# A change to a kernel

A Trainium2 kernel in raw Bass. Each change is traced through the code before it is run; then its result is given, and at the end why.

## The inputs

The reference program's inputs, by name, type and shape:

~~~text
L0_attn_x: float32 [8, 512, 256]
L0_attn_W_q: float32 [256, 256]
L0_attn_W_k: float32 [256, 256]
L0_attn_W_v: float32 [256, 256]
L0_attn_W_o: float32 [256, 256]
L0_ffn_gate_w: float32 [16, 256]
L0_ffn_gate_bias: float32 [16]
L0_ffn_Wg: float32 [16, 128, 256]
L0_ffn_Wu: float32 [16, 128, 256]
L0_ffn_Wd: float32 [16, 256, 128]
L0_ffn_Ws_g: float32 [256, 256]
L0_ffn_Ws_u: float32 [256, 256]
L0_ffn_Ws_d: float32 [256, 256]
~~~

## The kernel

This version passes the check below. Parts that the changes do not touch are left out, as marked.

~~~python
import numpy as np
import concourse.bass as bass
from concourse import mybir
from contextlib import ExitStack
B, T, D = 8, 512, 256
P = 128
NT = T // P
KD = D // P
H, DH = 16, 16
HALF = DH // 2
QUADS, PAIRS = H // 4, H // 2
E, FI, TOPK, NG = 16, 128, 4, 4
EPG = E // NG
SHARED = 2
UNITS = SHARED + E
EPS = 1e-5
ROUTE_SCALE = 2.5
SCALE = DH ** -0.5
MASKED = -1e38
BIG = 1e30
Q_PART = [0, 0, 0, 1, 1, 2]
K_PART = [0, 1, 2, 0, 1, 0]
SLOTS = len(Q_PART)
ROWS = SLOTS * DH
MROWS = ROWS + 3
C_QKV = 0
C_O = C_QKV + KD * 3 * D
C_SG = C_O + KD * D
C_SU = C_SG + KD * D
C_SD = C_SU + KD * D
C_GATE = C_SD + KD * D
C_ALL = C_GATE + KD * E
EXP_COLS = KD * FI * 2 + D
N_S = PAIRS * NT
N_ST = QUADS * NT * 2
N_AV = QUADS * NT
N_STACK = 2 * 2 * SLOTS
def attention_plan():
    plan = [("S", 0, qb) for qb in range(NT)] + [("S", 1, qb) for qb in range(NT)]
# ... lines 40 to 54 left out
                plan.append(("MT", q + 1))
        if q == 1:
            plan.append(("XT",))
    plan += [("AV", QUADS - 1, NT - 1), ("OT", QUADS - 1)]
    return plan
PLAN = attention_plan()
def block_kernel(nc, x, w_small, w_exp, rope, ties, bias, out):
    fp32, fp32r, bf16 = mybir.dt.float32, mybir.dt.float32r, mybir.dt.bfloat16
    ALU, ACT, AX = mybir.AluOpType, mybir.ActivationFunctionType, mybir.AxisListType
    ctx = ExitStack()
    with ctx:
        def sb(name, shape, dt=fp32):
            return ctx.enter_context(nc.sbuf_tensor(name, shape, dt))
        def sem(name):
            return ctx.enter_context(nc.semaphore(name))
        part_dram = nc.dram_tensor("part_scratch", (4, P, 3, T), bf16, kind="Internal").ap()
        cw_dram = nc.dram_tensor("cw_scratch", (E, T), fp32, kind="Internal").ap()
        w_hi = sb("w_hi", [P, C_ALL], fp32r)
        w_lo = sb("w_lo", [P, C_ALL], fp32r)
        w_raw = sb("w_raw", [P, E * EXP_COLS])
        gu_hi = sb("gu_hi", [P, 2, 2 * KD * FI], fp32r)
        gu_lo = sb("gu_lo", [P, 2, 2 * KD * FI], fp32r)
        dn_hi = sb("dn_hi", [P, 3, D], fp32r)
        dn_lo = sb("dn_lo", [P, 3, D], fp32r)
        rope_t = sb("rope_t", [P, 2, T])
        tie_t = sb("tie_t", [P, E * E + NG * NG])
        bias_t = sb("bias_t", [P, NT * E])
        ident = sb("ident", [P, P])
        ident_b = sb("ident_b", [P, P], bf16)
        mask_f = sb("mask_f", [P, P])
        mask_b = sb("mask_b", [P, P], bf16)
        minus_half = sb("minus_half", [P, NT])
        x_ln = sb("x_ln", [P, NT, D])
# ... lines 88 to 91 left out
        rstd1 = sb("rstd1", [P, NT])
        xt_hi = sb("xt_hi", [P, KD, T], fp32r)
        xt_lo = sb("xt_lo", [P, KD, T], fp32r)
        rot = sb("rot", [P, 4, T])
        part = sb("part", [P, 2, 2, 3, T], bf16)
        q_st = sb("q_st", [P, H, T], bf16)
        k_st = sb("k_st", [P, H, T], bf16)
        v_sb = sb("v_sb", [P, NT, H, 32])
        nmax = sb("nmax", [P, NT, H])
        mres = sb("mres", [P, 2, NT, 4])
        mpart = sb("mpart", [P, NT, 3, 4], bf16)
        mrow = sb("mrow", [12, T], bf16)
        prob = sb("prob", [P, 2, 4, T])
        o_t = sb("o_t", [P, T])
        rden = sb("rden", [P, NT, 4])
        ht_hi = sb("ht_hi", [P, KD, T], fp32r)
        ht_lo = sb("ht_lo", [P, KD, T], fp32r)
# ... lines 109 to 129 left out
        ring = [ctx.enter_context(nc.psum_tensor(f"ring{i}", [P, 2, T], fp32)) for i in range(4)]
        O_BANK, M_BANK = ring[3][:, 0, :], ring[3][:, 1, :]
# ... lines 132 to 135 left out
        s_pool0 = sem("pool_constants")
        s_dve0 = sem("dve_constants")
        s_whi = sem("weights_high")
        s_wlo = sem("weights_low")
# ... lines 140 to 151 left out
        s_rot = sem("rotary_products")
        s_sum = sem("rotary_sums")
        s_phi = sem("part_high")
        s_pres = sem("part_residual")
        s_pmid = sem("part_middle")
        s_plo = sem("part_low")
        s_pout = [sem(f"parts_stored{n}") for n in range(4)]
        s_stack = sem("stacked")
# ... lines 160 to 165 left out
        s_ST = sem("scores_transposed")
# ... lines 167 to 190 left out
        s_cwrow = sem("gates_rows")
        s_cwout = sem("gates_stored")
        s_cwb = [sem(f"gates_broadcast{i}") for i in range(4)]
        s_whs = sem("expert_high")
        s_wls = sem("expert_low")
        s_gu = sem("gate_up")
        s_silu = sem("silu")
        s_t = sem("silu_times_up")
# ... lines 199 to 201 left out
        s_d = sem("down")
# ... lines 203 to 207 left out
        def at(b, per_seq, n):
            return b * per_seq + n
        def seq(b):
            return bass.ds(b, 1) if not isinstance(b, int) else slice(b, b + 1)
        block = ctx.enter_context(nc.Block())
        @block.sync
        def _(sp):
            sp.dma_start(stage, w_small).then_inc(s_small, 16)
            def load_x(b, first=False):
                if not first:
                    sp.wait_ge(s_xnT, b)
                sp.dma_start(x_ln[:, :, :], x[seq(b)].rearrange("a (t p) d -> p (a t) d", p=P)).then_inc(s_x, 16)
            def load_x1(b):
                sp.dma_start(x1[:, :, :], x[seq(b)].rearrange("a (t p) d -> p (a t) d", p=P)).then_inc(s_x1in, 16)
            def stack(b, first=False):
                if first:
                    sp.wait_ge(s_wlo, 1)
                else:
                    sp.wait_ge(s_ST, b * N_ST)
                for n in range(4):
                    sp.wait_ge(s_plo, at(b, 4, n + 1))
                    sp.dma_start(part_dram[n], part[:, n // 2, n % 2, :, :]).then_inc(s_pout[n], 16)
                for n in range(4):
                    dst, parts = ((q_st, Q_PART), (k_st, K_PART))[n // 2]
                    sp.wait_ge(s_pout[n], at(b, 16, 16))
                    for s in range(SLOTS):
                        r = s * DH + (n % 2) * HALF
                        by_pair = part_dram[n, :, parts[s], :].rearrange("(h j) t -> j h t", j=HALF)
                        sp.dma_start(dst[r:r + HALF, :, :], by_pair).then_inc(s_stack, 16)
            def attend(b):
                for q in range(QUADS):
                    sp.wait_ge(s_mrow, at(b, QUADS, q + 1))
                    sp.dma_start(q_st[ROWS:MROWS, 4 * q:4 * q + 4, :],
                                 mrow[:, :]).then_inc(s_mdma, 16)
            def ffn(b, last=False):
                sp.wait_ge(s_cwrow, at(b, 1, 1))
                sp.dma_start(cw_dram, cw_t[:, :]).then_inc(s_cwout, 16)
                sp.wait_ge(s_cwout, at(b, 16, 16))
                for e in range(E):
                    if e >= 4:
                        sp.wait_ge(s_a, at(b, E, e - 3))
                    sp.dma_start(cwb[:, e % 4, :], cw_dram[e:e + 1, :].to_broadcast([P, T])).then_inc(s_cwb[e % 4], 16)
                sp.wait_ge(s_fln, at(b, FLN, FLN))
                sp.dma_start(out[seq(b)].rearrange("a (t p) d -> p (a t) d", p=P), xn2[:, :, :]).then_inc(s_out, 16)
                sp.wait_ge(s_out, at(b, 16, 16))
            load_x(0, first=True)
            sp.dma_start(rope_t[:, :, :], rope).then_inc(s_const, 16)
            sp.dma_start(tie_t[:, :], ties).then_inc(s_const, 16)
            sp.dma_start(bias_t[:, :], bias).then_inc(s_const, 16)
            load_x1(0)
            for e in range(0, E, 4):
                sp.dma_start(w_raw[:, e * EXP_COLS:(e + 4) * EXP_COLS], w_exp[:, e * EXP_COLS:(e + 4) * EXP_COLS]
                             ).then_inc(s_wexp, 16)
            stack(0, first=True)
            with sp.Fori(0, B - 1) as i:
                load_x(i + 1)
                attend(i)
                stack(i + 1)
                ffn(i)
                load_x1(i + 1)
            attend(B - 1)
            ffn(B - 1, last=True)
        @block.gpsimd
        def _(pool):
            pool.memset(ident[:, :], 0.0).then_inc(s_pool0, 1)
            pool.memset(mask_f[:, :], 0.0).then_inc(s_pool0, 1)
            pool.memset(minus_half[:, :], -0.5).then_inc(s_pool0, 1)
            pool.memset(v_sb[:, :, :, :], 0.0).then_inc(s_pool0, 1)
            pool.memset(k_st[:, :, :], 1.0).then_inc(s_pool0, 1)
            pool.wait_ge(s_pool0, 5)
            pool.affine_select(out=ident[:, :], in_=ident[:, :], compare_op=ALU.not_equal, fill=1.0,
                               base=0, pattern=[[-1, P]], channel_multiplier=1).then_inc(s_pool0, 1)
            pool.affine_select(out=mask_f[:, :], in_=mask_f[:, :], compare_op=ALU.is_ge, fill=MASKED,
                               base=0, pattern=[[-1, P]], channel_multiplier=1).then_inc(s_pool0, 1)
            pool.memset(v_sb[:, :, :, DH:DH + 1], 1.0).then_inc(s_pool0, 1)
            def norm(b):
                pool.wait_ge(s_stat1, at(b, N_STAT, N_STAT))
                pool.tensor_tensor(rstd1[:, :], ve1[:, :], minus_half[:, :], ALU.pow).then_inc(s_pow1, 1)
            def project(b):
                for qk in range(2):
                    pool.wait_ge(s_rot, at(b, 8, 4 * qk + 4))
                    pool.tensor_tensor(rot[:, 0, :], rot[:, 0, :], rot[:, 1, :], ALU.subtract).then_inc(s_sum, 1)
                    pool.tensor_tensor(rot[:, 2, :], rot[:, 2, :], rot[:, 3, :], ALU.add).then_inc(s_sum, 1)
            def attend(b):
                for u in range(N_AV):
                    pool.wait_ge(s_exp, at(b, N_ST, 2 * u + 2))
                    pool.sem_inc(s_seen_pool, 1)
                    diag = prob[:, u % 2, :, 0:P]
                    pool.affine_select(out=diag, in_=diag, compare_op=ALU.is_ge, fill=0.0, base=0,
                                       pattern=[[0, 4], [1, P]], channel_multiplier=-1).then_inc(s_tri, 1)
                for n in range(2):
                    pool.wait_ge(s_lnv, at(b, 2, n + 1))
                    pool.tensor_tensor(rstd2[:, :], ve2[:, :], minus_half[:, :], ALU.pow).then_inc(s_lnr, 1)
            def ffn(b):
                for u in range(SHARED, UNITS):
                    e = u - SHARED
                    pool.wait_ge(s_whs, at(b, E, e + 1))
                    raw = w_raw[:, e * EXP_COLS:(e + 1) * EXP_COLS]
                    gu = 2 * KD * FI
                    pool.tensor_tensor(gu_lo[:, u % 2, :], raw[:, 0:gu], gu_hi[:, u % 2, :], ALU.subtract)
                    pool.tensor_tensor(dn_lo[:, u % 3, :], raw[:, gu:], dn_hi[:, u % 3, :],
                                       ALU.subtract).then_inc(s_wls, 1)
                pool.wait_ge(s_fv, at(b, 1, 1))
                pool.tensor_tensor(rstd2[:, :], ve2[:, :], minus_half[:, :], ALU.pow).then_inc(s_fr, 1)
            norm(0)
            project(0)
            with pool.Fori(0, B - 1) as i:
                norm(i + 1)
                attend(i)
                project(i + 1)
                ffn(i)
            attend(B - 1)
            ffn(B - 1)
        @block.vector
        def _(dve):
            dve.wait_ge(s_pool0, 8)
            dve.tensor_copy(ident_b[:, :], ident[:, :]).then_inc(s_dve0, 1)
            dve.tensor_copy(mask_b[:, :], mask_f[:, :]).then_inc(s_dve0, 1)
            dve.wait_ge(s_whi, 1)
            dve.tensor_tensor(w_lo[:, :], stage, w_hi[:, :], ALU.subtract).then_inc(s_wlo, 1)
            def norm(b, first=False):
                dve.wait_ge(s_x, at(b, 16, 16))
                for t in range(NT):
                    dve.bn_stats(st1[:, t, :], x_ln[:, t, :]).then_inc(s_stat1, 1)
                for t in range(NT):
                    dve.wait_ge(s_stat1, at(b, N_STAT, t + 1))
                    dve.sem_inc(s_seen_dve, 1)
                    dve.bn_aggr(mv1[:, t, :], st1[:, t, :]).then_inc(s_stat1, 1)
                dve.wait_ge(s_stat1, at(b, N_STAT, 2 * NT))
                dve.tensor_scalar(ve1[:, :], mv1[:, :, 1], EPS, None, ALU.add).then_inc(s_stat1, 1)
                dve.wait_ge(s_pow1, at(b, 1, 1))
                for t in range(NT):
                    dve.tensor_scalar(xn[:, t, :], x_ln[:, t, :], mv1[:, t, 0:1], rstd1[:, t:t + 1],
                                      ALU.subtract, ALU.mult).then_inc(s_xn, 1)
            def xt_low(b, slot):
                dve.wait_ge(s_xthi, at(b, 1, 1))
                dve.tensor_tensor(xt_lo[:, :, :], slot[:, :, :], xt_hi[:, :, :], ALU.subtract).then_inc(s_xtlo, 1)
            def project(b, first=False):
                if first:
                    dve.wait_ge(s_const, 48)
                else:
                    dve.wait_ge(s_stack, b * N_STACK * 16)
                cos, sin = rope_t[:, 0, :], rope_t[:, 1, :]
                for qk in range(2):
                    dve.wait_ge(s_qk, at(b, 2, qk + 1))
                    if qk:
                        dve.wait_ge(s_plo, at(b, 4, 2))
                    even, odd = ring[1 + qk][:, 0, :], ring[1 + qk][:, 1, :]
                    for n, (src, tab) in enumerate(((even, cos), (odd, sin), (even, sin), (odd, cos))):
                        dve.tensor_tensor(rot[:, n, :], src, tab, ALU.mult).then_inc(s_rot, 1)
                    for eo in range(2):
                        n, full = 2 * qk + eo, rot[:, 2 * eo, :]
                        dve.wait_ge(s_phi, at(b, 4, n + 1))
                        dve.tensor_tensor(rot[:, 2 * eo + 1, :], full, part[:, qk, eo, 0, :],
                                          ALU.subtract).then_inc(s_pres, 1)
                        dve.wait_ge(s_pmid, at(b, 4, n + 1))
                        dve.tensor_tensor(part[:, qk, eo, 2, :], rot[:, 2 * eo + 1, :], part[:, qk, eo, 1, :],
                                          ALU.subtract).then_inc(s_plo, 1)
            def row_max(b, n_s, slot, pair, qb):
                dve.wait_ge(s_S, at(b, N_S, n_s + 1))
                n = (qb + 1) * P
                dve.tensor_reduce(nmax[:, qb, 2 * pair:2 * pair + 2], slot[:, :, 0:n], AX.X, ALU.max,
                                  negate=True).then_inc(s_max, 1)
            def split_max(b, q):
                full = nmax[:, :, 4 * q:4 * q + 4]
# ... lines 373 to 405 left out
            def attend(b, nxt):
                n_s = n = 0
                for step in PLAN:
                    if step[0] in ("S", "ST", "XT"):
                        slot = ring[(n + 1) % 3]
                        n += 1
                    if step[0] == "S":
                        row_max(b, n_s, slot, step[1], step[2])
                        n_s += 1
                    elif step[0] == "MT":
                        split_max(b, step[1])
                    elif step[0] == "OT":
                        head_rows(b, step[1])
                    elif step[0] == "XT" and nxt is not None:
                        xt_low(nxt, slot)
                dve.wait_ge(s_athi, at(b, 1, 1))
                dve.tensor_tensor(ht_lo[:, :, :], ring[0][:, :, :], ht_hi[:, :, :], ALU.subtract).then_inc(s_atlo, 1)
                proj = ring[0][:, :, :].rearrange("p a (c d) -> p (a c) d", d=D)
                dve.wait_ge(s_op, at(b, 1, 1))
                statistics(lambda t: proj[:, t, :], s_ln, 0, s_lnv, LN_STEPS, b)
                dve.wait_ge(s_lnr, at(b, 2, 1))
                for t in range(NT):
                    dve.tensor_scalar(xn2[:, t, :], proj[:, t, :], mv2[:, t, 0:1], rstd2[:, t:t + 1],
                                      ALU.subtract, ALU.mult).then_inc(s_ln, 1)
                for t in range(NT):
                    dve.wait_ge(s_ln, at(b, LN_STEPS, 2 * NT + t + 1))
                    dve.tensor_tensor(x1[:, t, :], x1[:, t, :], xn2[:, t, :], ALU.add).then_inc(s_ln, 1)
                dve.wait_ge(s_ln, at(b, LN_STEPS, 4 * NT))
                statistics(lambda t: x1[:, t, :], s_ln, 4 * NT, s_lnv, LN_STEPS, b)
                dve.wait_ge(s_lnr, at(b, 2, 2))
                for t in range(NT):
                    dve.tensor_scalar(xn2[:, t, :], x1[:, t, :], mv2[:, t, 0:1], rstd2[:, t:t + 1],
                                      ALU.subtract, ALU.mult).then_inc(s_xn2, 1)
            def route(b):
# ... lines 440 to 483 left out
                                       r_s[:, 2, :].unsqueeze(2).to_broadcast([P, NT, E]), ALU.mult))
                assert count[0] == ROUTE_STEPS
                dve.tensor_scalar(cw[:, :, :], t_e(r_d[:, 1, :]), ROUTE_SCALE, None, ALU.mult).then_inc(s_cw, 1)
            def ffn(b):
                dve.wait_ge(s_hthi, at(b, 1, 1))
                dve.tensor_tensor(ht_lo[:, :, :], ring[0][:, :, :], ht_hi[:, :, :], ALU.subtract).then_inc(s_htlo, 1)
                route(b)
                def low(u):
                    dve.wait_ge(s_ahi, at(b, UNITS, u + 1))
                    dve.tensor_tensor(a_lo[:, u % 2, :], act[:, u % 2, :], a_hi[:, u % 2, :],
                                      ALU.subtract).then_inc(s_alo, 1)
                for u in range(UNITS):
                    if u >= 2:
                        dve.wait_ge(s_alo, at(b, UNITS, u - 1))
                    dve.wait_ge(s_silu, at(b, UNITS, u + 1))
                    dve.tensor_tensor(act[:, u % 2, :], silu[:, u % 2, :], ring[1 + u % 3][:, 1, :],
                                      ALU.mult).then_inc(s_t, 1)
                    if u >= SHARED:
                        e = u - SHARED
                        dve.wait_ge(s_t, at(b, UNITS, u + 1))
                        dve.wait_ge(s_cwb[e % 4], at(b, 16 * (E // 4), 16 * (e // 4 + 1)))
                        dve.tensor_tensor(act[:, u % 2, :], act[:, u % 2, :], cwb[:, e % 4, :],
                                          ALU.mult).then_inc(s_a, 1)
                    if u >= 1:
                        low(u - 1)
                low(UNITS - 1)
                y = ring[0][:, :, :].rearrange("p a (c d) -> p (a c) d", d=D)
                dve.wait_ge(s_d, at(b, UNITS, UNITS))
                dve.tensor_tensor(xn2[:, :, :], y, xn2[:, :, :], ALU.add).then_inc(s_y, 1)
                dve.wait_ge(s_y, at(b, 1, 2))
                statistics(lambda t: xn2[:, t, :], s_fln, 0, s_fv, FLN, b)
                dve.wait_ge(s_fr, at(b, 1, 1))
                for t in range(NT):
                    dve.tensor_scalar(xn2[:, t, :], xn2[:, t, :], mv2[:, t, 0:1], rstd2[:, t:t + 1],
                                      ALU.subtract, ALU.mult).then_inc(s_fln, 1)
                for t in range(NT):
                    dve.wait_ge(s_fln, at(b, FLN, 2 * NT + t + 1))
                    dve.tensor_tensor(xn2[:, t, :], xn2[:, t, :], x1[:, t, :], ALU.add).then_inc(s_fln, 1)
            norm(0, first=True)
            xt_low(0, ring[0])
            dve.memset(r_s[:, :, :], 0.0).then_inc(s_y, 1)
            project(0, first=True)
            with dve.Fori(0, B - 1) as i:
                norm(i + 1)
                attend(i, i + 1)
                project(i + 1)
                ffn(i)
            attend(B - 1, None)
            ffn(B - 1)
        @block.scalar
        def _(act_e):
            act_e.wait_ge(s_small, 16)
            act_e.activation(w_hi[:, :], stage, ACT.Copy).then_inc(s_whi, 1)
            def xt_high(b, slot, first=False):
                act_e.wait_ge(s_xnT, at(b, 1, 1))
                if not first:
                    act_e.wait_ge(s_v, b)
                act_e.activation(xt_hi[:, :, :], slot[:, :, :], ACT.Copy).then_inc(s_xthi, 1)
            def project(b, first=False):
                if first:
                    act_e.wait_ge(s_pool0, 8)
                else:
                    act_e.wait_ge(s_av, b * N_AV)
                act_e.wait_ge(s_v, at(b, 1, 1))
                v = ring[0][:, :, :].rearrange("p a (c h d) -> p (a c) h d", c=2, h=H)
                for t in range(NT):
                    act_e.activation(v_sb[:, t, :, 0:DH], v[:, t, :, :], ACT.Copy).then_inc(s_vsb, 1)
                if not first:
                    act_e.wait_ge(s_stack, b * N_STACK * 16)
                for qk in range(2):
                    for eo in range(2):
                        n = 2 * qk + eo
                        act_e.wait_ge(s_sum, at(b, 4, n + 1))
                        act_e.activation(part[:, qk, eo, 0, :], rot[:, 2 * eo, :], ACT.Copy).then_inc(s_phi, 1)
                        act_e.wait_ge(s_pres, at(b, 4, n + 1))
                        act_e.activation(part[:, qk, eo, 1, :], rot[:, 2 * eo + 1, :], ACT.Copy).then_inc(s_pmid, 1)
            def attend(b, nxt):
                n = n_st = 0
                for step in PLAN:
                    if step[0] in ("S", "ST", "XT"):
                        slot = ring[(n + 1) % 3]
                        n += 1
                    if step[0] == "ST":
                        _, q, kb, half = step
                        u, width = q * NT + kb, T - kb * P
                        act_e.wait_ge(s_ST, at(b, N_ST, n_st + 1))
                        if u >= 2 and half == 0:
                            act_e.wait_ge(s_av, at(b, N_AV, u - 1))
                        act_e.activation(prob[:, u % 2, 2 * half:2 * half + 2, 0:width], slot[:, :, 0:width],
                                         ACT.Exp, scale=SCALE).then_inc(s_exp, 1)
                        n_st += 1
                    elif step[0] == "MT":
                        q = step[1]
                        act_e.wait_ge(s_mT, at(b, QUADS, q + 1))
                        if q:
                            act_e.wait_ge(s_mdma, at(b, 16 * QUADS, 16 * q))
                        act_e.activation(mrow[:, :], m_bf[0:12, 0:T], ACT.Copy).then_inc(s_mrow, 1)
                    elif step[0] == "AV" and step[2] == NT - 1:
                        q = step[1]
                        act_e.wait_ge(s_av, at(b, N_AV, (q + 1) * NT))
                        if q:
                            act_e.wait_ge(s_oT, at(b, QUADS, q))
                        act_e.activation(o_t[:, :], O_BANK, ACT.Copy).then_inc(s_o, 1)
                    elif step[0] == "XT" and nxt is not None:
                        xt_high(nxt, slot)
                act_e.wait_ge(s_aT, at(b, 1, 1))
                act_e.activation(ht_hi[:, :, :], ring[0][:, :, :], ACT.Copy).then_inc(s_athi, 1)
            def ffn(b):
                act_e.wait_ge(s_hT, at(b, 1, 1))
                act_e.activation(ht_hi[:, :, :], ring[0][:, :, :], ACT.Copy).then_inc(s_hthi, 1)
                act_e.wait_ge(s_logit, at(b, 1, 1))
                act_e.activation(r_sc[:, :], M_BANK[:, 0:NT * E], ACT.Sigmoid).then_inc(s_score, 1)
                def expert_high(u):
                    e = u - SHARED
                    act_e.wait_ge(s_gu, at(b, UNITS, max(1, u - 1) if u >= 4 else 1))
                    if u >= 5:
                        act_e.wait_ge(s_d, at(b, UNITS, u - 2))
                    raw = w_raw[:, e * EXP_COLS:(e + 1) * EXP_COLS]
                    gu = 2 * KD * FI
                    act_e.activation(gu_hi[:, u % 2, :], raw[:, 0:gu], ACT.Copy)
                    act_e.activation(dn_hi[:, u % 3, :], raw[:, gu:], ACT.Copy).then_inc(s_whs, 1)
                def silu_of(u):
                    act_e.wait_ge(s_gu, at(b, UNITS, u + 1))
                    if u >= 2:
                        act_e.wait_ge(s_t, at(b, UNITS, u - 1))
                    act_e.activation(silu[:, u % 2, :], ring[1 + u % 3][:, 0, :], ACT.Silu).then_inc(s_silu, 1)
                def high(u):
                    if u < SHARED:
                        act_e.wait_ge(s_t, at(b, UNITS, u + 1))
                    else:
                        act_e.wait_ge(s_a, at(b, E, u - SHARED + 1))
                    if u >= 2:
                        act_e.wait_ge(s_d, at(b, UNITS, u - 1))
                    act_e.activation(a_hi[:, u % 2, :], act[:, u % 2, :], ACT.Copy).then_inc(s_ahi, 1)
                act_e.wait_ge(s_wexp, 64)
                for u in range(UNITS):
                    silu_of(u)
                    if u >= 1:
                        high(u - 1)
                    if u == 1:
                        act_e.wait_ge(s_cwT, at(b, 1, 1))
                        act_e.activation(cw_t[:, :], ring[0][0:E, 0, :], ACT.Copy).then_inc(s_cwrow, 1)
                    if u == 0:
                        expert_high(SHARED)
                        expert_high(SHARED + 1)
                    elif u + 2 >= 4 and u + 2 < UNITS:
                        expert_high(u + 2)
                high(UNITS - 1)
            xt_high(0, ring[0], first=True)
            project(0, first=True)
            with act_e.Fori(0, B - 1) as i:
                attend(i, i + 1)
                project(i + 1)
                ffn(i)
            attend(B - 1, None)
            ffn(B - 1)
        @block.tensor
        def _(pe):
            pe.wait_ge(s_pool0, 8)
            pe.wait_ge(s_dve0, 2)
            def split_product(dst, l_hi, l_lo, r_hi, r_lo, start, stop, **kw):
                pe.matmul(dst, l_lo, r_hi, start=start, stop=False, **kw)
                pe.matmul(dst, l_hi, r_lo, start=False, stop=False, **kw)
                return pe.matmul(dst, l_hi, r_hi, start=False, stop=stop, **kw)
            def weight(tile, col, k, width, m, n):
                c = col + k * width + m
                return tile[:, c:c + n]
# ... lines 651 to 655 left out
            def xt(b, slot):
                pe.wait_ge(s_xn, at(b, NT, NT))
                transpose_rows(slot, xn).then_inc(s_xnT, 1)
            def project(b, first=False):
                if first:
                    pe.wait_ge(s_wlo, 1)
                pe.wait_ge(s_xthi, at(b, 1, 1))
                pe.wait_ge(s_xtlo, at(b, 1, 1))
                for qk in range(2):
                    for eo in range(2):
                        m = (2 * qk + eo) * P
                        for k in range(KD):
                            last = split_product(ring[1 + qk][:, eo, :],
                                                 weight(w_hi, C_QKV, k, 3 * D, m, P), weight(w_lo, C_QKV, k, 3 * D, m, P),
                                                 xt_hi[:, k, :], xt_lo[:, k, :], k == 0, k == KD - 1)
                    last.then_inc(s_qk, 1)
                if not first:
                    pe.wait_ge(s_ln, at(b, LN_STEPS, 0) - (LN_STEPS - 3 * NT))
                for t in range(NT):
                    dst = ring[0][:, t // 2, (t % 2) * D:(t % 2 + 1) * D]
                    tok = slice(t * P, (t + 1) * P)
                    for k in range(KD):
                        last = split_product(dst, xt_hi[:, k, tok], xt_lo[:, k, tok],
                                             weight(w_hi, C_QKV, k, 3 * D, 2 * D, D),
                                             weight(w_lo, C_QKV, k, 3 * D, 2 * D, D), k == 0, k == KD - 1)
                last.then_inc(s_v, 1)
# ... lines 682 to 768 left out
            def ffn(b, nxt):
# ... lines 770 to 783 left out
                def gate_up(u):
                    if u < 2 and nxt is not None:
                        pe.wait_ge(s_rot, at(nxt, 8, 4 * u + 4))
                    if u == 2:
                        pe.wait_ge(s_score, at(b, 1, 1))
                    if u >= 3:
                        pe.wait_ge(s_t, at(b, UNITS, u - 2))
                    if u >= SHARED:
                        pe.wait_ge(s_wls, at(b, E, u - SHARED + 1))
                    for n in range(2):
                        for k in range(KD):
                            if u < SHARED:
# ... lines 796 to 800 left out
                            last = split_product(ring[1 + u % 3][:, n, :], hi, lo, ht_hi[:, k, :], ht_lo[:, k, :],
                                                 k == 0, k == KD - 1)
                    last.then_inc(s_gu, 1)
                def down(u):
                    if u == 0:
                        pe.wait_ge(s_cwrow, at(b, 1, 1))
                    pe.wait_ge(s_alo, at(b, UNITS, u + 1))
                    if u < SHARED:
                        hi, lo = weight(w_hi, C_SD, u, D, 0, D), weight(w_lo, C_SD, u, D, 0, D)
                    else:
                        hi, lo = dn_hi[:, u % 3, :], dn_lo[:, u % 3, :]
                    for t in range(NT):
                        tok = slice(t * P, (t + 1) * P)
                        last = split_product(ring[0][:, t // 2, (t % 2) * D:(t % 2 + 1) * D],
                                             a_hi[:, u % 2, tok], a_lo[:, u % 2, tok], hi, lo,
                                             u == 0 and t % 2 == 0, u == UNITS - 1, skip_group_check=True)
                    last.then_inc(s_d, 1)
                gate_up(0)
                gate_up(1)
# ... lines 820 to 835 left out
N_STAT = 2 * NT + 1
LN_STEPS = 6 * NT
ROUTE_STEPS = 28
FLN = 4 * NT
def pack_small(w_q, w_k, w_v, w_o, gate_w, ws_g, ws_u, ws_d):
    def halves(w):
        pairs = w.reshape(H, HALF, 2, D)
        return [pairs[:, :, 0].reshape(P, D).T, pairs[:, :, 1].reshape(P, D).T]
    def tiles(wt):
        return [wt[k * P:(k + 1) * P] for k in range(KD)]
# ... lines 846 to 857 left out
def rope_tables():
    inv = (np.float32(10000.0) ** (np.float32(-2.0) * np.arange(HALF, dtype=np.float32) / np.float32(DH))).astype(np.float32)
    ang = np.arange(T, dtype=np.float32)[None, :] * np.tile(inv, H)[:, None]
    return np.ascontiguousarray(np.stack([np.cos(ang), np.sin(ang)], axis=1).astype(np.float32))
def tie_tables():
    def lower(n):
        return (np.arange(n)[None, :] < np.arange(n)[:, None]).astype(np.float32).reshape(-1)
    row = np.concatenate([lower(E), lower(NG)])
    return np.ascontiguousarray(np.broadcast_to(row, (P, row.size)))
def kernel(L0_attn_x, L0_attn_W_q, L0_attn_W_k, L0_attn_W_v, L0_attn_W_o, L0_ffn_gate_w, L0_ffn_gate_bias,
# ... lines 868 to 881 left out
    ins = [nc.dram_tensor(n, v.shape, mybir.dt.from_np(v.dtype), kind="ExternalInput").ap() for n, v in arrays.items()]
    out = nc.dram_tensor("out", (B, T, D), mybir.dt.float32, kind="ExternalOutput").ap()
# ... lines 884 to 887 left out
~~~

## The check

Each version is built for the chip and then run in the instruction-level simulator with its race detector on. The run must end, and the outputs must be finite and agree with the reference within bounds. A version can fail by a data race, a semaphore race, a deadlock, NaN or inf, wrong values, a read of memory that it has not written, or a refusal by the build. The simulator fills memory that was never written with NaN and refuses most reads of bytes that still belong to an earlier tile. The race detector takes semaphore waits and drains, with what follows from them, as order. Queue order serves between TensorE's matmuls and transposes, except in the row-tile case below; on another engine it does not order a compute instruction's write after an earlier compute instruction's read, whatever the distance. It also counts as data races, when nothing orders them, two engines on one PSUM bank and 32-partition quadrant, reads included; two matmuls from different row tiles of one tiling mode into one bank and quadrant; and two Pool instructions in which different Q7 cores both read or both write the same 16 partitions, the cores being counted from each operand's start partition. A wait on an engine's compute instruction covers its earlier compute instructions. Most reads of SBUF or PSUM bytes last written under another tensor's name are refused, padding included.

## Change 1, to the kernel above

~~~diff
--- before.py
+++ after.py
@@ -30,7 +30,12 @@
 C_SD = C_SU + KD * D
 C_GATE = C_SD + KD * D
 C_ALL = C_GATE + KD * E
-EXP_COLS = KD * FI * 2 + D
+GU_COLS = KD * FI * 2
+EXP_COLS = GU_COLS + D
+ROT = [(0, 1, 2, 3), (4, 5, 1, 3)]
+SUM = [0, 2, 4, 1]
+SPARE = [3, 5]
+PART_UNIT = 2
 N_S = PAIRS * NT
 N_ST = QUADS * NT * 2
 N_AV = QUADS * NT
@@ -55,6 +60,8 @@
                 plan.append(("MT", q + 1))
         if q == 1:
             plan.append(("XT",))
+        if q == 0:
+            plan.append(("LN",))
     plan += [("AV", QUADS - 1, NT - 1), ("OT", QUADS - 1)]
     return plan
 PLAN = attention_plan()
@@ -74,14 +81,13 @@
         w_raw = sb("w_raw", [P, E * EXP_COLS])
         gu_hi = sb("gu_hi", [P, 2, 2 * KD * FI], fp32r)
         gu_lo = sb("gu_lo", [P, 2, 2 * KD * FI], fp32r)
-        dn_hi = sb("dn_hi", [P, 3, D], fp32r)
-        dn_lo = sb("dn_lo", [P, 3, D], fp32r)
+        dn_hi = sb("dn_hi", [P, 2, D], fp32r)
+        dn_lo = sb("dn_lo", [P, 2, D], fp32r)
         rope_t = sb("rope_t", [P, 2, T])
         tie_t = sb("tie_t", [P, E * E + NG * NG])
         bias_t = sb("bias_t", [P, NT * E])
         ident = sb("ident", [P, P])
         ident_b = sb("ident_b", [P, P], bf16)
-        mask_f = sb("mask_f", [P, P])
         mask_b = sb("mask_b", [P, P], bf16)
         minus_half = sb("minus_half", [P, NT])
         x_ln = sb("x_ln", [P, NT, D])
@@ -92,7 +98,7 @@
         rstd1 = sb("rstd1", [P, NT])
         xt_hi = sb("xt_hi", [P, KD, T], fp32r)
         xt_lo = sb("xt_lo", [P, KD, T], fp32r)
-        rot = sb("rot", [P, 4, T])
+        rot = sb("rot", [P, 6, T])
         part = sb("part", [P, 2, 2, 3, T], bf16)
         q_st = sb("q_st", [P, H, T], bf16)
         k_st = sb("k_st", [P, H, T], bf16)
@@ -100,8 +106,9 @@
         nmax = sb("nmax", [P, NT, H])
         mres = sb("mres", [P, 2, NT, 4])
         mpart = sb("mpart", [P, NT, 3, 4], bf16)
-        mrow = sb("mrow", [12, T], bf16)
+        mrow = rot[:, 5, :].bitcast(bf16)[0:12, 0:T]
         prob = sb("prob", [P, 2, 4, T])
+        mask_f = prob[:, 0, 0, 0:P]
         o_t = sb("o_t", [P, T])
         rden = sb("rden", [P, NT, 4])
         ht_hi = sb("ht_hi", [P, KD, T], fp32r)
@@ -191,8 +198,10 @@
         s_cwrow = sem("gates_rows")
         s_cwout = sem("gates_stored")
         s_cwb = [sem(f"gates_broadcast{i}") for i in range(4)]
-        s_whs = sem("expert_high")
-        s_wls = sem("expert_low")
+        s_guhi = sem("gate_up_weights_high")
+        s_gulo = sem("gate_up_weights_low")
+        s_dnhi = sem("down_weights_high")
+        s_dnlo = sem("down_weights_low")
         s_gu = sem("gate_up")
         s_silu = sem("silu")
         s_t = sem("silu_times_up")
@@ -209,6 +218,9 @@
             return b * per_seq + n
         def seq(b):
             return bass.ds(b, 1) if not isinstance(b, int) else slice(b, b + 1)
+        def expert(u, col, n):
+            c = (u - SHARED) * EXP_COLS + col
+            return w_raw[:, c:c + n]
         block = ctx.enter_context(nc.Block())
         @block.sync
         def _(sp):
@@ -219,31 +231,32 @@
                 sp.dma_start(x_ln[:, :, :], x[seq(b)].rearrange("a (t p) d -> p (a t) d", p=P)).then_inc(s_x, 16)
             def load_x1(b):
                 sp.dma_start(x1[:, :, :], x[seq(b)].rearrange("a (t p) d -> p (a t) d", p=P)).then_inc(s_x1in, 16)
-            def stack(b, first=False):
-                if first:
-                    sp.wait_ge(s_wlo, 1)
-                else:
-                    sp.wait_ge(s_ST, b * N_ST)
-                for n in range(4):
-                    sp.wait_ge(s_plo, at(b, 4, n + 1))
-                    sp.dma_start(part_dram[n], part[:, n // 2, n % 2, :, :]).then_inc(s_pout[n], 16)
-                for n in range(4):
-                    dst, parts = ((q_st, Q_PART), (k_st, K_PART))[n // 2]
-                    sp.wait_ge(s_pout[n], at(b, 16, 16))
-                    for s in range(SLOTS):
-                        r = s * DH + (n % 2) * HALF
-                        by_pair = part_dram[n, :, parts[s], :].rearrange("(h j) t -> j h t", j=HALF)
-                        sp.dma_start(dst[r:r + HALF, :, :], by_pair).then_inc(s_stack, 16)
+            def store_parts(b, n):
+                sp.wait_ge(s_plo, at(b, 4, n + 1))
+                sp.dma_start(part_dram[n], part[:, n // 2, n % 2, :, :]).then_inc(s_pout[n], 16)
+            def stack(b, n):
+                dst, parts = ((q_st, Q_PART), (k_st, K_PART))[n // 2]
+                sp.wait_ge(s_pout[n], at(b, 16, 16))
+                for s in range(SLOTS):
+                    r = s * DH + (n % 2) * HALF
+                    by_pair = part_dram[n, :, parts[s], :].rearrange("(h j) t -> j h t", j=HALF)
+                    sp.dma_start(dst[r:r + HALF, :, :], by_pair).then_inc(s_stack, 16)
             def attend(b):
                 for q in range(QUADS):
                     sp.wait_ge(s_mrow, at(b, QUADS, q + 1))
                     sp.dma_start(q_st[ROWS:MROWS, 4 * q:4 * q + 4, :],
                                  mrow[:, :]).then_inc(s_mdma, 16)
-            def ffn(b, last=False):
+            def ffn(b, nxt):
                 sp.wait_ge(s_cwrow, at(b, 1, 1))
                 sp.dma_start(cw_dram, cw_t[:, :]).then_inc(s_cwout, 16)
                 sp.wait_ge(s_cwout, at(b, 16, 16))
                 for e in range(E):
+                    if nxt is not None and 6 <= e < 10:
+                        store_parts(nxt, e - 6)
+                    if nxt is not None and 8 <= e < 12:
+                        if e == 8:
+                            sp.wait_ge(s_ST, nxt * N_ST)
+                        stack(nxt, e - 8)
                     if e >= 4:
                         sp.wait_ge(s_a, at(b, E, e - 3))
                     sp.dma_start(cwb[:, e % 4, :], cw_dram[e:e + 1, :].to_broadcast([P, T])).then_inc(s_cwb[e % 4], 16)
@@ -258,26 +271,29 @@
             for e in range(0, E, 4):
                 sp.dma_start(w_raw[:, e * EXP_COLS:(e + 4) * EXP_COLS], w_exp[:, e * EXP_COLS:(e + 4) * EXP_COLS]
                              ).then_inc(s_wexp, 16)
-            stack(0, first=True)
+            sp.wait_ge(s_wlo, 1)
+            for n in range(4):
+                store_parts(0, n)
+            for n in range(4):
+                stack(0, n)
             with sp.Fori(0, B - 1) as i:
                 load_x(i + 1)
                 attend(i)
-                stack(i + 1)
-                ffn(i)
+                ffn(i, i + 1)
                 load_x1(i + 1)
             attend(B - 1)
-            ffn(B - 1, last=True)
+            ffn(B - 1, None)
         @block.gpsimd
         def _(pool):
             pool.memset(ident[:, :], 0.0).then_inc(s_pool0, 1)
-            pool.memset(mask_f[:, :], 0.0).then_inc(s_pool0, 1)
+            pool.memset(mask_f, 0.0).then_inc(s_pool0, 1)
             pool.memset(minus_half[:, :], -0.5).then_inc(s_pool0, 1)
             pool.memset(v_sb[:, :, :, :], 0.0).then_inc(s_pool0, 1)
             pool.memset(k_st[:, :, :], 1.0).then_inc(s_pool0, 1)
             pool.wait_ge(s_pool0, 5)
             pool.affine_select(out=ident[:, :], in_=ident[:, :], compare_op=ALU.not_equal, fill=1.0,
                                base=0, pattern=[[-1, P]], channel_multiplier=1).then_inc(s_pool0, 1)
-            pool.affine_select(out=mask_f[:, :], in_=mask_f[:, :], compare_op=ALU.is_ge, fill=MASKED,
+            pool.affine_select(out=mask_f, in_=mask_f, compare_op=ALU.is_ge, fill=MASKED,
                                base=0, pattern=[[-1, P]], channel_multiplier=1).then_inc(s_pool0, 1)
             pool.memset(v_sb[:, :, :, DH:DH + 1], 1.0).then_inc(s_pool0, 1)
             def norm(b):
@@ -285,11 +301,15 @@
                 pool.tensor_tensor(rstd1[:, :], ve1[:, :], minus_half[:, :], ALU.pow).then_inc(s_pow1, 1)
             def project(b):
                 for qk in range(2):
+                    ec, os, es, oc = ROT[qk]
+                    pool.wait_ge(s_rot, at(b, 8, 4 * qk + 2))
+                    pool.tensor_tensor(rot[:, ec, :], rot[:, ec, :], rot[:, os, :], ALU.subtract).then_inc(s_sum, 1)
                     pool.wait_ge(s_rot, at(b, 8, 4 * qk + 4))
-                    pool.tensor_tensor(rot[:, 0, :], rot[:, 0, :], rot[:, 1, :], ALU.subtract).then_inc(s_sum, 1)
-                    pool.tensor_tensor(rot[:, 2, :], rot[:, 2, :], rot[:, 3, :], ALU.add).then_inc(s_sum, 1)
-            def attend(b):
+                    pool.tensor_tensor(rot[:, es, :], rot[:, es, :], rot[:, oc, :], ALU.add).then_inc(s_sum, 1)
+            def attend(b, nxt):
                 for u in range(N_AV):
+                    if u == NT and nxt is not None:
+                        norm(nxt)
                     pool.wait_ge(s_exp, at(b, N_ST, 2 * u + 2))
                     pool.sem_inc(s_seen_pool, 1)
                     diag = prob[:, u % 2, :, 0:P]
@@ -299,33 +319,38 @@
                     pool.wait_ge(s_lnv, at(b, 2, n + 1))
                     pool.tensor_tensor(rstd2[:, :], ve2[:, :], minus_half[:, :], ALU.pow).then_inc(s_lnr, 1)
             def ffn(b):
-                for u in range(SHARED, UNITS):
-                    e = u - SHARED
-                    pool.wait_ge(s_whs, at(b, E, e + 1))
-                    raw = w_raw[:, e * EXP_COLS:(e + 1) * EXP_COLS]
-                    gu = 2 * KD * FI
-                    pool.tensor_tensor(gu_lo[:, u % 2, :], raw[:, 0:gu], gu_hi[:, u % 2, :], ALU.subtract)
-                    pool.tensor_tensor(dn_lo[:, u % 3, :], raw[:, gu:], dn_hi[:, u % 3, :],
-                                       ALU.subtract).then_inc(s_wls, 1)
+                def gate_up_low(u):
+                    pool.wait_ge(s_guhi, at(b, E, u - SHARED + 1))
+                    pool.tensor_tensor(gu_lo[:, u % 2, :], expert(u, 0, GU_COLS), gu_hi[:, u % 2, :],
+                                       ALU.subtract).then_inc(s_gulo, 1)
+                def down_low(u):
+                    pool.wait_ge(s_dnhi, at(b, E, u - SHARED + 1))
+                    pool.tensor_tensor(dn_lo[:, u % 2, :], expert(u, GU_COLS, D), dn_hi[:, u % 2, :],
+                                       ALU.subtract).then_inc(s_dnlo, 1)
+                for u in range(UNITS + 1):
+                    for v in ((SHARED, SHARED + 1) if u == 0 else (u + 2,)):
+                        if SHARED <= v < UNITS and not (u == 1 and v == 3):
+                            gate_up_low(v)
+                    if u - 1 >= SHARED:
+                        down_low(u - 1)
                 pool.wait_ge(s_fv, at(b, 1, 1))
                 pool.tensor_tensor(rstd2[:, :], ve2[:, :], minus_half[:, :], ALU.pow).then_inc(s_fr, 1)
             norm(0)
             project(0)
             with pool.Fori(0, B - 1) as i:
-                norm(i + 1)
-                attend(i)
+                attend(i, i + 1)
                 project(i + 1)
                 ffn(i)
-            attend(B - 1)
+            attend(B - 1, None)
             ffn(B - 1)
         @block.vector
         def _(dve):
             dve.wait_ge(s_pool0, 8)
             dve.tensor_copy(ident_b[:, :], ident[:, :]).then_inc(s_dve0, 1)
-            dve.tensor_copy(mask_b[:, :], mask_f[:, :]).then_inc(s_dve0, 1)
+            dve.tensor_copy(mask_b[:, :], mask_f).then_inc(s_dve0, 1)
             dve.wait_ge(s_whi, 1)
             dve.tensor_tensor(w_lo[:, :], stage, w_hi[:, :], ALU.subtract).then_inc(s_wlo, 1)
-            def norm(b, first=False):
+            def norm(b):
                 dve.wait_ge(s_x, at(b, 16, 16))
                 for t in range(NT):
                     dve.bn_stats(st1[:, t, :], x_ln[:, t, :]).then_inc(s_stat1, 1)
@@ -345,24 +370,29 @@
             def project(b, first=False):
                 if first:
                     dve.wait_ge(s_const, 48)
-                else:
-                    dve.wait_ge(s_stack, b * N_STACK * 16)
                 cos, sin = rope_t[:, 0, :], rope_t[:, 1, :]
                 for qk in range(2):
                     dve.wait_ge(s_qk, at(b, 2, qk + 1))
-                    if qk:
-                        dve.wait_ge(s_plo, at(b, 4, 2))
                     even, odd = ring[1 + qk][:, 0, :], ring[1 + qk][:, 1, :]
                     for n, (src, tab) in enumerate(((even, cos), (odd, sin), (even, sin), (odd, cos))):
-                        dve.tensor_tensor(rot[:, n, :], src, tab, ALU.mult).then_inc(s_rot, 1)
-                    for eo in range(2):
-                        n, full = 2 * qk + eo, rot[:, 2 * eo, :]
-                        dve.wait_ge(s_phi, at(b, 4, n + 1))
-                        dve.tensor_tensor(rot[:, 2 * eo + 1, :], full, part[:, qk, eo, 0, :],
-                                          ALU.subtract).then_inc(s_pres, 1)
-                        dve.wait_ge(s_pmid, at(b, 4, n + 1))
-                        dve.tensor_tensor(part[:, qk, eo, 2, :], rot[:, 2 * eo + 1, :], part[:, qk, eo, 1, :],
-                                          ALU.subtract).then_inc(s_plo, 1)
+                        if qk and n >= 2:
+                            dve.wait_ge(s_sum, at(b, 4, n - 1))
+                        dve.tensor_tensor(rot[:, ROT[qk][n], :], src, tab, ALU.mult).then_inc(s_rot, 1)
+            def part_residual(b, n):
+                dve.wait_ge(s_phi, at(b, 4, n + 1))
+                if n >= 2:
+                    dve.wait_ge(s_plo, at(b, 4, n - 1))
+                dve.tensor_tensor(rot[:, SPARE[n % 2], :], rot[:, SUM[n], :], part[:, n // 2, n % 2, 0, :],
+                                  ALU.subtract).then_inc(s_pres, 1)
+            def part_low(b, n):
+                dve.wait_ge(s_pmid, at(b, 4, n + 1))
+                dve.tensor_tensor(part[:, n // 2, n % 2, 2, :], rot[:, SPARE[n % 2], :], part[:, n // 2, n % 2, 1, :],
+                                  ALU.subtract).then_inc(s_plo, 1)
+            def parts_step(b, n):
+                if n < 4:
+                    part_residual(b, n)
+                if n >= 1:
+                    part_low(b, n - 1)
             def row_max(b, n_s, slot, pair, qb):
                 dve.wait_ge(s_S, at(b, N_S, n_s + 1))
                 n = (qb + 1) * P
@@ -416,6 +446,8 @@
                         split_max(b, step[1])
                     elif step[0] == "OT":
                         head_rows(b, step[1])
+                    elif step[0] == "LN" and nxt is not None:
+                        norm(nxt)
                     elif step[0] == "XT" and nxt is not None:
                         xt_low(nxt, slot)
                 dve.wait_ge(s_athi, at(b, 1, 1))
@@ -484,7 +516,7 @@
                                        r_s[:, 2, :].unsqueeze(2).to_broadcast([P, NT, E]), ALU.mult))
                 assert count[0] == ROUTE_STEPS
                 dve.tensor_scalar(cw[:, :, :], t_e(r_d[:, 1, :]), ROUTE_SCALE, None, ALU.mult).then_inc(s_cw, 1)
-            def ffn(b):
+            def ffn(b, nxt):
                 dve.wait_ge(s_hthi, at(b, 1, 1))
                 dve.tensor_tensor(ht_lo[:, :, :], ring[0][:, :, :], ht_hi[:, :, :], ALU.subtract).then_inc(s_htlo, 1)
                 route(b)
@@ -506,6 +538,8 @@
                                           ALU.mult).then_inc(s_a, 1)
                     if u >= 1:
                         low(u - 1)
+                    if nxt is not None and PART_UNIT <= u < PART_UNIT + 5:
+                        parts_step(nxt, u - PART_UNIT)
                 low(UNITS - 1)
                 y = ring[0][:, :, :].rearrange("p a (c d) -> p (a c) d", d=D)
                 dve.wait_ge(s_d, at(b, UNITS, UNITS))
@@ -519,17 +553,18 @@
                 for t in range(NT):
                     dve.wait_ge(s_fln, at(b, FLN, 2 * NT + t + 1))
                     dve.tensor_tensor(xn2[:, t, :], xn2[:, t, :], x1[:, t, :], ALU.add).then_inc(s_fln, 1)
-            norm(0, first=True)
+            norm(0)
             xt_low(0, ring[0])
             dve.memset(r_s[:, :, :], 0.0).then_inc(s_y, 1)
             project(0, first=True)
+            for n in range(5):
+                parts_step(0, n)
             with dve.Fori(0, B - 1) as i:
-                norm(i + 1)
                 attend(i, i + 1)
                 project(i + 1)
-                ffn(i)
+                ffn(i, i + 1)
             attend(B - 1, None)
-            ffn(B - 1)
+            ffn(B - 1, None)
         @block.scalar
         def _(act_e):
             act_e.wait_ge(s_small, 16)
@@ -548,15 +583,16 @@
                 v = ring[0][:, :, :].rearrange("p a (c h d) -> p (a c) h d", c=2, h=H)
                 for t in range(NT):
                     act_e.activation(v_sb[:, t, :, 0:DH], v[:, t, :, :], ACT.Copy).then_inc(s_vsb, 1)
-                if not first:
+            def parts_step(b, n, first=False):
+                if n == 0 and not first:
                     act_e.wait_ge(s_stack, b * N_STACK * 16)
-                for qk in range(2):
-                    for eo in range(2):
-                        n = 2 * qk + eo
-                        act_e.wait_ge(s_sum, at(b, 4, n + 1))
-                        act_e.activation(part[:, qk, eo, 0, :], rot[:, 2 * eo, :], ACT.Copy).then_inc(s_phi, 1)
-                        act_e.wait_ge(s_pres, at(b, 4, n + 1))
-                        act_e.activation(part[:, qk, eo, 1, :], rot[:, 2 * eo + 1, :], ACT.Copy).then_inc(s_pmid, 1)
+                if n < 4:
+                    act_e.wait_ge(s_sum, at(b, 4, n + 1))
+                    act_e.activation(part[:, n // 2, n % 2, 0, :], rot[:, SUM[n], :], ACT.Copy).then_inc(s_phi, 1)
+                if n >= 1:
+                    m = n - 1
+                    act_e.wait_ge(s_pres, at(b, 4, m + 1))
+                    act_e.activation(part[:, m // 2, m % 2, 1, :], rot[:, SPARE[m % 2], :], ACT.Copy).then_inc(s_pmid, 1)
             def attend(b, nxt):
                 n = n_st = 0
                 for step in PLAN:
@@ -588,20 +624,18 @@
                         xt_high(nxt, slot)
                 act_e.wait_ge(s_aT, at(b, 1, 1))
                 act_e.activation(ht_hi[:, :, :], ring[0][:, :, :], ACT.Copy).then_inc(s_athi, 1)
-            def ffn(b):
+            def ffn(b, nxt):
                 act_e.wait_ge(s_hT, at(b, 1, 1))
                 act_e.activation(ht_hi[:, :, :], ring[0][:, :, :], ACT.Copy).then_inc(s_hthi, 1)
                 act_e.wait_ge(s_logit, at(b, 1, 1))
                 act_e.activation(r_sc[:, :], M_BANK[:, 0:NT * E], ACT.Sigmoid).then_inc(s_score, 1)
-                def expert_high(u):
-                    e = u - SHARED
-                    act_e.wait_ge(s_gu, at(b, UNITS, max(1, u - 1) if u >= 4 else 1))
-                    if u >= 5:
-                        act_e.wait_ge(s_d, at(b, UNITS, u - 2))
-                    raw = w_raw[:, e * EXP_COLS:(e + 1) * EXP_COLS]
-                    gu = 2 * KD * FI
-                    act_e.activation(gu_hi[:, u % 2, :], raw[:, 0:gu], ACT.Copy)
-                    act_e.activation(dn_hi[:, u % 3, :], raw[:, gu:], ACT.Copy).then_inc(s_whs, 1)
+                def gate_up_high(u):
+                    act_e.wait_ge(s_gu, at(b, UNITS, u - 1 if u >= 4 else 1))
+                    act_e.activation(gu_hi[:, u % 2, :], expert(u, 0, GU_COLS), ACT.Copy).then_inc(s_guhi, 1)
+                def down_high(u):
+                    if u >= 4:
+                        act_e.wait_ge(s_d, at(b, UNITS, u - 1))
+                    act_e.activation(dn_hi[:, u % 2, :], expert(u, GU_COLS, D), ACT.Copy).then_inc(s_dnhi, 1)
                 def silu_of(u):
                     act_e.wait_ge(s_gu, at(b, UNITS, u + 1))
                     if u >= 2:
@@ -624,19 +658,26 @@
                         act_e.wait_ge(s_cwT, at(b, 1, 1))
                         act_e.activation(cw_t[:, :], ring[0][0:E, 0, :], ACT.Copy).then_inc(s_cwrow, 1)
                     if u == 0:
-                        expert_high(SHARED)
-                        expert_high(SHARED + 1)
-                    elif u + 2 >= 4 and u + 2 < UNITS:
-                        expert_high(u + 2)
+                        gate_up_high(SHARED)
+                        gate_up_high(SHARED + 1)
+                    elif 4 <= u + 2 < UNITS:
+                        gate_up_high(u + 2)
+                    if u - 1 >= SHARED:
+                        down_high(u - 1)
+                    if nxt is not None and PART_UNIT <= u < PART_UNIT + 5:
+                        parts_step(nxt, u - PART_UNIT)
                 high(UNITS - 1)
+                down_high(UNITS - 1)
             xt_high(0, ring[0], first=True)
             project(0, first=True)
+            for n in range(5):
+                parts_step(0, n, first=True)
             with act_e.Fori(0, B - 1) as i:
                 attend(i, i + 1)
                 project(i + 1)
-                ffn(i)
+                ffn(i, i + 1)
             attend(B - 1, None)
-            ffn(B - 1)
+            ffn(B - 1, None)
         @block.tensor
         def _(pe):
             pe.wait_ge(s_pool0, 8)
@@ -789,7 +830,7 @@
                     if u >= 3:
                         pe.wait_ge(s_t, at(b, UNITS, u - 2))
                     if u >= SHARED:
-                        pe.wait_ge(s_wls, at(b, E, u - SHARED + 1))
+                        pe.wait_ge(s_gulo, at(b, E, u - SHARED + 1))
                     for n in range(2):
                         for k in range(KD):
                             if u < SHARED:
@@ -808,7 +849,8 @@
                     if u < SHARED:
                         hi, lo = weight(w_hi, C_SD, u, D, 0, D), weight(w_lo, C_SD, u, D, 0, D)
                     else:
-                        hi, lo = dn_hi[:, u % 3, :], dn_lo[:, u % 3, :]
+                        pe.wait_ge(s_dnlo, at(b, E, u - SHARED + 1))
+                        hi, lo = dn_hi[:, u % 2, :], dn_lo[:, u % 2, :]
                     for t in range(NT):
                         tok = slice(t * P, (t + 1) * P)
                         last = split_product(ring[0][:, t // 2, (t % 2) * D:(t % 2 + 1) * D],
~~~

### Trace

1. The diff, in order.
- Constants: `GU_COLS`, `ROT`, `SUM`, `SPARE`, `PART_UNIT = 2`. The plan gains `("LN",)` after q 0.
- Buffers: `dn_hi`/`dn_lo` go from 3 to 2 slots and `rot` from 4 to 6. `mrow` becomes a bf16 view of `rot[:, 5]`, and `mask_f` a view of `prob[:, 0, 0, 0:P]`.
- Semaphores: `s_whs`/`s_wls` become `s_guhi`, `s_gulo`, `s_dnhi`, `s_dnlo`.
- SP: `stack` is split into `store_parts`/`stack` and placed inside `ffn` at e 6..11; the prologue calls both directly.
- Pool: `project` sums by `ROT`; `norm` moves to u == 4 of `attend`; expert lows are split.
- DVE: `project` keeps only products and loses its `s_stack` and `s_plo` waits. Residuals move to `parts_step`, run at units 2..6 of `ffn`, or right after `project(0)`.
- ACT: the same split; expert highs are split.
- PE: waits on `s_gulo` and `s_dnlo`, with `u % 2` slots for `dn`.

2. `mask_f` in `prob`. Pool memsets it, `pool.wait_ge(s_pool0, 5)` orders the select, and DVE copies it after `s_pool0` 8. Could an Exp overwrite it before the copy? PE starts behind `pe.wait_ge(s_dve0, 2)`, and every Exp waits on PE's `s_ST`. Closed, and both names are one tensor.

3. `mrow` in `rot[:, 5]`: 12 partitions, 512 bf16 = 1024 of the slot's 2048 bytes. ACT writes it after `s_mT`. That follows DVE's `split_max` and so DVE's earlier `part_low(b, 3)`. The next write of slot 5 by `project(b+1)` comes after DVE's `s_athi` wait, which follows ACT and PE work of the attention. PE's wait on `s_mdma` is in left-out lines, so this link is not settled from print.

4. Space: `rot` +4096 bytes per partition, `dn` -2048, `mask_f` -512, `mrow` -1024, net +512. Some allocations are left out and growth is small.

5. Expert slots. ACT at u=0 writes gu 2 and 3; u=2 writes 4 after `s_gu` 3; u=3 writes 5 after `s_gu` 4, then `down_high(2)`. Slot `u % 2` was last read by gate_up(u-2), which is `s_gu` count u-1. Down: `down_high(4)` at u=5 waits `s_d` 3, so down(2) is done; the last, 17, waits `s_d` 16. Pool's lows follow `s_guhi`/`s_dnhi`, so their slots inherit these waits, and Pool's order (2, 3, 4, 5 with down 2) matches ACT's. PE waits `s_gulo` and `s_dnlo`. These hold.

6. `norm` in attention. Does DVE block Pool? DVE at LN waits `s_pow1` from Pool at u=4, which has passed `s_exp` 8, the eight Exps of q 0. Those are ACT and PE work of q 0, and DVE's LN step comes after q 0. The plan body is partly left out, so only the printed order is taken. No cycle is visible.

7. SP in `ffn`. At e=6 `store_parts(nxt, 0)` needs `s_plo` 1, produced by DVE at u=3; e=9 needs `s_plo` 4, produced at u=6. SP has then passed `s_a` 5, which is unit 6. DVE unit 11 is the first to need gates row 9. No cycle. The removed DVE wait on `s_stack` is covered for `part`: ACT waits it at n == 0, and DVE's `part_low` follows `s_pmid`.

8. Rotary slots in `project`. For qk=0 the products fill 0, 1, 2, 3. Pool sum 1 reads 0 and 1, sum 2 reads 2 and 3. For qk=1 the products go to 4, 5, 1, 3. Slot 1 is written after `s_sum` 1 and slot 3 after `s_sum` 2, by `dve.wait_ge(s_sum, at(b, 4, n - 1))`. Sum 3 reads 4 and 5. Sum 4 reads 1 and 3: `rot[:, es, :], rot[:, oc, :], ALU.add` with es=1, oc=3. All products are ordered.

9. Residuals. `part_residual(b, 0)` writes `rot[:, SPARE[0]]`, slot 3, and n=1 writes slot 5. Slot 3 still holds the odd*cos operand of sum 4, and slot 5 the odd*sin operand of sum 3. Is DVE held until Pool has read them? Its only wait at n=0 is `dve.wait_ge(s_phi, at(b, 4, n + 1))`, so `s_phi` 1. ACT gives that after `act_e.wait_ge(s_sum, at(b, 4, n + 1))`, so `s_sum` 1.

10. Middle trip, in `ffn(i, i + 1)` at u=2. DVE has waited `s_silu` 3. ACT's silu(2) waited `s_gu` 3; PE's gate_up(2) waited `s_gulo` 1; Pool issues `gate_up_low(2)` after all of `project(i + 1)`. A wait on Pool's later instruction covers its earlier ones, so sums 3 and 4 are behind. `PART_UNIT = 2` closes the loop case.

11. Prologue, b=0: `project(0, first=True)` is followed at once by `parts_step(0, n)`, with no expert chain between. DVE's last product waits `s_sum` 2, writes slot 3 and raises `s_rot` to 8. Its next instruction is `part_residual(0, 0)`, waiting only `s_phi` 1. ACT's path is `s_pool0` 8, `s_v` 1, four `v_sb` copies, `s_sum` 1. `s_v` comes from PE, whose printed waits there are `s_wlo`, `s_xthi`, `s_xtlo`; none follows sum 3 or 4. So DVE's residual write of slot 3 has no order against Pool's sum 4, which reads slot 3 after `s_rot` 8. The engines run in parallel and synchronise only by semaphores, as the Trainium skill's architecture page states.

12. Slot 5 repeats it: `part_residual(0, 1)` waits `s_phi` 2, so `s_sum` 2, while sum 3 reads slot 5. The next one, n=2, waits `s_phi` 3, behind `s_sum` 3, too late for either. The earlier code wrote slot `2 * eo + 1` only after the sum that had read it.

13. Weighing. The certain fault is in the prologue of batch 0: DVE writes `rot[:, 3]` against Pool's read, with no wait joining them on any schedule; slot 5 adds a second pair. The sum could also take a residual in place of odd*cos and spoil K, but the race detector should report the unordered access before any output is compared. Nothing printed fails earlier at build. The forecast is a data race.

Verdict before the run: it fails with a data race (chance of passing: 4 in 100).

### Result

The version failed with a data race.

~~~text
RaceCondition: Single-core race (core 0)
WRITE(rot) without proper synchronization with prior op READ(rot) which is Pool instruction #18, but this WRITE is only synchronized with Pool instructions through #16.
Prior Instruction I-318 :  PL TensorTensor wait:S[rotary_products]>=8 out=[dt.float32@rot_set+512:[[3072, 128], [1, 512]]] in=[dt.float32@rot_set+512:[[3072, 128], [1, 512]], dt.float32@rot_set+1536:[[3072, 128], [1, 512]]] op=AluOpType.add  update:S[rotary_sums]++1
Current Instruction I-710 : DVE TensorTensor wait:S[part_high]>=1 out=[dt.float32@rot_set+1536:[[3072, 128], [1, 512]]] in=[dt.float32@rot_set:[[3072, 128], [1, 512]], dt.bfloat16@part_set:[[6144, 128], [1, 512]]] op=AluOpType.subtract  update:S[part_residual]++1
~~~

## Trying a fix

Steps 9, 11 and 12 found this fault. Pool #18 is sum 4, reading slot 3 at `rot_set+1536`; I-710 is `part_residual(0, 0)`, behind `part_high` 1 only. Its write needs `s_sum` 4, which also covers sum 3's read of slot 5.

~~~diff
--- before.py
+++ after.py
@@ -381,4 +381,6 @@
             def part_residual(b, n):
                 dve.wait_ge(s_phi, at(b, 4, n + 1))
+                if n == 0:
+                    dve.wait_ge(s_sum, at(b, 4, 4))
                 if n >= 2:
                     dve.wait_ge(s_plo, at(b, 4, n - 1))
~~~

With `s_sum` 4 passed at n=0, Pool has finished reading slots 3 and 5 before any residual lands there. Sums 3 and 4 need only `s_rot` 8, which DVE raises before it reaches the residuals, so no cycle arises. Later reuse of both slots already follows `s_pmid` and `s_plo`. No space changes. What remains is a fault hidden so far: the `mrow` reuse of slot 5, the moved norm or the SP order, each resting partly on left-out lines. Chance of passing: 84 in 100.

The patched version passed the check.

The run confirms that one wait in `part_residual` ends the race under the check; the patched version was not run on a chip. The patch cures the fault, since the writer now waits for the last readers. In the prologue the first residual now follows sums 3 and 4, which its write of slot 3 requires because sum 4 reads that slot. In the loop the order existed already, so the wait could also stand once before the prologue's `parts_step(0, n)` calls.

## Why change 1 failed

The rule is that a write into a slot has to be ordered, by its own wait or through a chain of waits, after every earlier instruction on another engine that reads the slot, and a count raised by an earlier sum does not cover a later one. It comes from the check's race report. The Trainium skill's architecture page, already named in step 11, gives the ground for it on the chip.

A chip can be harmed: nothing orders the residual after sum 4, so it may replace odd*cos before Pool reads it and spoil a K half (not run).

The old kernel wrote slot `2 * eo + 1` only behind the sum that had read it.

The trace in hindsight. The forecast was right. Step 11 decided it: the prologue has no expert chain between `project(0, first=True)` and `parts_step(0, n)`.

The recounted values hold: +512 bytes in step 4, `s_exp` 8 in step 6, `s_a` 5 as unit 6 in step 7.

The second pair, slot 5 in step 12, was not reported by the run. It is absent from the patched version, since the wait on `s_sum` 4 covers sum 3. The pass also settles for the check step 3's open `mrow` link and step 6's plan order, which rested on left-out lines. Step 10's loop order was argued from printed lines, except that PE's calls after `gate_up(1)` are left out. The pass does not test that chain, since the added wait supplies the same order in the loop.

To carry over. When a change reuses an operand slot as scratch, compare what the writer's waits imply, chains included, with every earlier instruction that reads that slot, separately for the prologue and the loop. Here the loop's expert chain supplied an order that the prologue lacked.
